# Interleaving the per-group output combine (gather, gate, multiply, store) with the last block's C stage in the shared walk on all engines

A Trainium2 kernel in raw Bass, reviewed for correctness before it was run.

## The reference

~~~python
import numpy as np
import jax
import jax.numpy as jnp
def _softmax(x, axis=-1):
    return jax.nn.softmax(x, axis=axis)
def _gelu(x):
    return jax.nn.gelu(x, approximate=True)
def _silu(x):
    return jax.nn.silu(x)
def _sigmoid(x):
    return jax.nn.sigmoid(x)
def _layernorm(x, axis=-1, eps=1e-05):
    m = jnp.mean(x, axis=axis, keepdims=True)
    v = jnp.var(x, axis=axis, keepdims=True)
    return (x - m) / jnp.sqrt(v + eps)
def _scatter_add(tgt, idx, src, axis=0):
    return tgt.at[idx].add(src)
def _segment_sum(src, seg, n):
    return jax.ops.segment_sum(src, seg, n)
kernel_name = 'mk_recurrent_d1_jaxref_r4_6bab86'
def setup_inputs(seed: int=0):
    np.random.seed(seed)
    _w = jnp.asarray
    def _L0_attn_setup():
        import jax, jax.numpy as jnp
        import numpy as np
        EPS = 1.1920929e-07
        def rmsnorm(x):
            return x * jax.lax.rsqrt(jnp.mean(x * x, axis=-1, keepdims=True) + EPS)
        def mamba_mixer(x, in_proj_w, conv_w, conv_b, x_proj_w, dt_proj_w, dt_proj_b, A_log, D, out_proj_w):
            B_, L, _ = x.shape
            d_inner, d_conv = conv_w.shape
            d_state = A_log.shape[1]
            dt_rank = dt_proj_w.shape[1]
            xz = x @ in_proj_w.T
            xp, z = jnp.split(xz, 2, axis=-1)
            xpad = jnp.pad(xp, ((0, 0), (d_conv - 1, 0), (0, 0)))
            xc = sum((xpad[:, k:k + L, :] * conv_w[:, k] for k in range(d_conv))) + conv_b
            xc = jax.nn.silu(xc)
            x_dbl = xc @ x_proj_w.T
            dt = jax.nn.softplus(x_dbl[..., :dt_rank] @ dt_proj_w.T + dt_proj_b)
            Bm = x_dbl[..., dt_rank:dt_rank + d_state]
            Cm = x_dbl[..., dt_rank + d_state:]
            A = -jnp.exp(A_log)
            def step(h, ts):
                dt_t, B_t, C_t, u_t = ts
                dA = jnp.exp(dt_t[..., None] * A)
                h = h * dA + (dt_t * u_t)[..., None] * B_t[:, None, :]
                y = jnp.einsum('bds,bs->bd', h, C_t)
                return (h, y)
            h0 = jnp.zeros((B_, d_inner, d_state), x.dtype)
            xs = (dt.transpose(1, 0, 2), Bm.transpose(1, 0, 2), Cm.transpose(1, 0, 2), xc.transpose(1, 0, 2))
            _, ys = jax.lax.scan(step, h0, xs)
            y = ys.transpose(1, 0, 2) + xc * D
            y = y * jax.nn.silu(z)
            return y @ out_proj_w.T
        key = jax.random.key(seed)
        ks = jax.random.split(key, 8)
        B, L, d_model = (2, 1024, 256)
        d_state, d_conv, expand = (16, 4, 2)
        d_inner = expand * d_model
        dt_rank = d_model // 16
        s = 0.02
        return {'x': jax.random.normal(ks[0], (B, L, d_model), jnp.float32), 'in_proj_w': jax.random.normal(ks[1], (2 * d_inner, d_model), jnp.float32) * s, 'conv_w': jax.random.normal(ks[2], (d_inner, d_conv), jnp.float32) * 0.2, 'conv_b': jnp.zeros((d_inner,), jnp.float32), 'x_proj_w': jax.random.normal(ks[3], (dt_rank + 2 * d_state, d_inner), jnp.float32) * s, 'dt_proj_w': jax.random.normal(ks[4], (d_inner, dt_rank), jnp.float32) * dt_rank ** (-0.5), 'dt_proj_b': jnp.full((d_inner,), -4.6, jnp.float32), 'A_log': jnp.log(jnp.broadcast_to(jnp.arange(1, d_state + 1, dtype=jnp.float32), (d_inner, d_state))), 'D': jnp.ones((d_inner,), jnp.float32), 'out_proj_w': jax.random.normal(ks[5], (d_model, d_inner), jnp.float32) * s, 'mlp_w1': jax.random.normal(ks[6], (4 * d_model, d_model), jnp.float32) * s, 'mlp_w2': jax.random.normal(ks[7], (d_model, 4 * d_model), jnp.float32) * s}
    _L0_attn_in = _L0_attn_setup()
    def _L0_ffn_setup():
        import jax, jax.numpy as jnp
        import numpy as np
        B, S, D, H, E = (2, 512, 256, 1024, 8)
        TOP_K = 2
        key = jax.random.key(seed)
        ks = jax.random.split(key, 5)
        scale = 0.02
        return {'x': jax.random.normal(ks[0], (B, S, D), dtype=jnp.float32), 'gate_w': jax.random.normal(ks[1], (D, E), dtype=jnp.float32) * scale, 'gate_b': jnp.zeros((E,), dtype=jnp.float32), 'w1': jax.random.normal(ks[2], (E, D, H), dtype=jnp.float32) * scale, 'b1': jnp.zeros((E, H), dtype=jnp.float32), 'w2': jax.random.normal(ks[3], (E, H, D), dtype=jnp.float32) * scale, 'b2': jnp.zeros((E, D), dtype=jnp.float32)}
    _L0_ffn_in = _L0_ffn_setup()
    _d = {'L0_attn_x': _L0_attn_in['x'], 'L0_attn_in_proj_w': _L0_attn_in['in_proj_w'], 'L0_attn_conv_w': _L0_attn_in['conv_w'], 'L0_attn_conv_b': _L0_attn_in['conv_b'], 'L0_attn_x_proj_w': _L0_attn_in['x_proj_w'], 'L0_attn_dt_proj_w': _L0_attn_in['dt_proj_w'], 'L0_attn_dt_proj_b': _L0_attn_in['dt_proj_b'], 'L0_attn_A_log': _L0_attn_in['A_log'], 'L0_attn_D': _L0_attn_in['D'], 'L0_attn_out_proj_w': _L0_attn_in['out_proj_w'], 'L0_attn_mlp_w1': _L0_attn_in['mlp_w1'], 'L0_attn_mlp_w2': _L0_attn_in['mlp_w2'], 'L0_ffn_gate_w': _L0_ffn_in['gate_w'], 'L0_ffn_gate_b': _L0_ffn_in['gate_b'], 'L0_ffn_w1': _L0_ffn_in['w1'], 'L0_ffn_b1': _L0_ffn_in['b1'], 'L0_ffn_w2': _L0_ffn_in['w2'], 'L0_ffn_b2': _L0_ffn_in['b2']}
    _x0 = _d['L0_attn_x']
    _d['L0_attn_x'] = jax.random.normal(jax.random.fold_in(jax.random.key(seed), 1), (2, 2048, 256), dtype=_x0.dtype)
    del _x0
    return _d
def reference(L0_attn_x, L0_attn_in_proj_w, L0_attn_conv_w, L0_attn_conv_b, L0_attn_x_proj_w, L0_attn_dt_proj_w, L0_attn_dt_proj_b, L0_attn_A_log, L0_attn_D, L0_attn_out_proj_w, L0_attn_mlp_w1, L0_attn_mlp_w2, L0_ffn_gate_w, L0_ffn_gate_b, L0_ffn_w1, L0_ffn_b1, L0_ffn_w2, L0_ffn_b2):
    def _L0_attn_ref(x, in_proj_w, conv_w, conv_b, x_proj_w, dt_proj_w, dt_proj_b, A_log, D, out_proj_w, mlp_w1, mlp_w2):
        import jax, jax.numpy as jnp
        import numpy as np
        EPS = 1.1920929e-07
        def rmsnorm(x):
            return x * jax.lax.rsqrt(jnp.mean(x * x, axis=-1, keepdims=True) + EPS)
        def mamba_mixer(x, in_proj_w, conv_w, conv_b, x_proj_w, dt_proj_w, dt_proj_b, A_log, D, out_proj_w):
            B_, L, _ = x.shape
            d_inner, d_conv = conv_w.shape
            d_state = A_log.shape[1]
            dt_rank = dt_proj_w.shape[1]
            xz = x @ in_proj_w.T
            xp, z = jnp.split(xz, 2, axis=-1)
            xpad = jnp.pad(xp, ((0, 0), (d_conv - 1, 0), (0, 0)))
            xc = sum((xpad[:, k:k + L, :] * conv_w[:, k] for k in range(d_conv))) + conv_b
            xc = jax.nn.silu(xc)
            x_dbl = xc @ x_proj_w.T
            dt = jax.nn.softplus(x_dbl[..., :dt_rank] @ dt_proj_w.T + dt_proj_b)
            Bm = x_dbl[..., dt_rank:dt_rank + d_state]
            Cm = x_dbl[..., dt_rank + d_state:]
            A = -jnp.exp(A_log)
            def step(h, ts):
                dt_t, B_t, C_t, u_t = ts
                dA = jnp.exp(dt_t[..., None] * A)
                h = h * dA + (dt_t * u_t)[..., None] * B_t[:, None, :]
                y = jnp.einsum('bds,bs->bd', h, C_t)
                return (h, y)
            h0 = jnp.zeros((B_, d_inner, d_state), x.dtype)
            xs = (dt.transpose(1, 0, 2), Bm.transpose(1, 0, 2), Cm.transpose(1, 0, 2), xc.transpose(1, 0, 2))
            _, ys = jax.lax.scan(step, h0, xs)
            y = ys.transpose(1, 0, 2) + xc * D
            y = y * jax.nn.silu(z)
            return y @ out_proj_w.T
        x = x + mamba_mixer(rmsnorm(x), in_proj_w, conv_w, conv_b, x_proj_w, dt_proj_w, dt_proj_b, A_log, D, out_proj_w)
        x = x + jax.nn.silu(rmsnorm(x) @ mlp_w1.T) @ mlp_w2.T
        return x
    def _L0_ffn_ref(x, gate_w, gate_b, w1, b1, w2, b2):
        import jax, jax.numpy as jnp
        import numpy as np
        B, S, D, H, E = (2, 512, 256, 1024, 8)
        TOP_K = 2
        gate_logits = jnp.einsum('bsd,de->bse', x, gate_w) + gate_b
        gate_weights = jax.nn.softmax(gate_logits, axis=-1)
        topk_values, topk_indices = jax.lax.top_k(gate_weights, TOP_K)
        hidden = jax.nn.relu(jnp.einsum('bsd,edh->bseh', x, w1) + b1)
        expert_out = jnp.einsum('bseh,ehd->bsed', hidden, w2) + b2
        sel = jnp.take_along_axis(expert_out, topk_indices[..., None], axis=2)
        return jnp.sum(topk_values[..., None] * sel, axis=2)
    x = L0_attn_x
    xn = _layernorm(x, axis=-1)
    s = _L0_attn_ref(xn, L0_attn_in_proj_w, L0_attn_conv_w, L0_attn_conv_b, L0_attn_x_proj_w, L0_attn_dt_proj_w, L0_attn_dt_proj_b, L0_attn_A_log, L0_attn_D, L0_attn_out_proj_w, L0_attn_mlp_w1, L0_attn_mlp_w2)
    g = _silu(_L0_ffn_ref(xn, L0_ffn_gate_w, L0_ffn_gate_b, L0_ffn_w1, L0_ffn_b1, L0_ffn_w2, L0_ffn_b2))
    x = x + s * g
    return x
_drawn_inputs = setup_inputs
def setup_inputs(seed=0):
    import zlib
    import numpy as np
    out = dict(_drawn_inputs(seed))
    spreads = {'L0_attn_conv_b': (0.0, 0.1),
     'L0_attn_dt_proj_b': (-4.599999904632568, 0.2),
     'L0_attn_D': (1.0, 0.2),
     'L0_ffn_gate_b': (0.0, 0.1),
     'L0_ffn_b1': (0.0, 0.1),
     'L0_ffn_b2': (0.0, 0.1)}
    factors = {}
    for name, (base, spread) in spreads.items():
        noise = np.random.default_rng([zlib.crc32(name.encode()), seed]).standard_normal(out[name].shape)
        drawn = base * np.exp(spread * noise) if base else spread * noise
        out[name] = jnp.asarray(drawn.astype(out[name].dtype))
    for name, factor in factors.items():
        out[name] = (out[name] * factor).astype(out[name].dtype)
    return out
~~~

## The kernel before

This version passed the check below.

Parts that the change does not touch are left out, as marked.

~~~python
from contextlib import ExitStack
import concourse.bass as bass
from concourse import mybir
F32 = mybir.dt.float32
I32 = mybir.dt.int32
ALU = mybir.AluOpType
ACT = mybir.ActivationFunctionType
AX_X = mybir.AxisListType.X
P = 128
BATCH, SEQ, DM = 2, 2048, 256
DI = 2 * DM
NS = 16
RK = 16
XD = RK + 2 * NS
TAPS = 4
NE, HID = 8, 1024
BT = 512
NB = BATCH * SEQ // BT
NT = BT // P
AT = NB * NT
KC = DM // P
DC = DI // P
HC = HID // P
SLOTS = 256
TILES = (2 * BATCH * SEQ + NE * (SLOTS - 1)) // SLOTS
ZTILES = TILES + 1
LN_EPS = 1e-5
RMS_EPS = 1.1920929e-07
P_CONVW = 0
P_CONVB = P_CONVW + DC * TAPS
P_DTB = P_CONVB + DC
P_D = P_DTB + DC
P_ALOG = P_D + DC
P_GATE = P_ALOG + NS * DC
P_XPROJ = P_GATE + KC * NE
P_END = P_XPROJ + DC * XD
W1_COLS = KC * HID + HC
A_USES = ["TR0", "TR1", "IN0", "IN1", "IN2", "IN3", "XD0", "XD1", "DT0", "DT1", "DT2", "DT3"]
C_USES = (["Z%d" % c for c in range(DC)] + ["OUT0", "OUT1", "T10", "T11"]
          + [w % q for q in range(2) for w in ("M1%d0", "M1%d1", "M1%d2", "M1%d3", "M2%d0", "M2%d1")])
M_USES = ["UP0", "UP1", "UP2", "UP3", "MT", "DN0", "DN1"]
PRE_C = NB * KC
PRE_M = 4
PER_BODY = 6
FIRST_BODY = 1
assert PER_BODY * (NB - 1 - FIRST_BODY) < TILES <= PER_BODY * (NB - FIRST_BODY)
assert PRE_C % 2 == 0 and len(A_USES) % 2 == 0 and len(C_USES) % 2 == 0 and PER_BODY * len(M_USES) % 2 == 0
A_WORK = {"LOADX": 0, "XR": 8, "TR0": 12, "TR1": 13, "HALO": 14, "IN0": 15, "IN1": 17, "IN2": 19, "IN3": 21,
          "CV0": 24, "SL0": 28, "CV1": 29, "SL1": 33, "CV2": 34, "SL2": 38, "CV3": 39, "SL3": 43, "HKEEP": 43,
          "XD0": 45, "XD1": 47, "BOUT": 48, "DT0": 50, "DT1": 51, "DT2": 52, "DT3": 53, "SP": 54, "DT": 57, "DTU": 59}
C_WORK = (["LOADN"] + ["Z%d" % c for c in range(DC)]
          + ["OUT0", "OUT1", "RMS", "NORM", "T10", "T11"]
          + [w % q for q in range(2) for w in ("M1%d0", "M1%d1", "M1%d2", "M1%d3", "M2%d0", "M2%d1")] + ["STORE"])
M_WORK = ["UP0", "UP1", "UP2", "UP3", "MT", "DN0", "DN1", "NEXT"]
COST = {"UP": 4, "MT": 1, "DN": 8, "TR": 1, "IN": 4, "XD": 4, "DT": 2, "Z": 4, "OU": 8, "T1": 1,
        "M1": 4, "M2": 8}
def cost(name):
    if name in ("DT", "DTU"):
        return 0
    return COST.get(name[:2], COST.get(name[:1], 0))
DELAY = {"LOADN": 0, "RMS": 12, "NORM": 12, "T11": 4, "OUT1": 4, "Z3": 4}
def spread(work, first, last):
    weight = [cost(w) + DELAY.get(w, 0) + C_WAIT for w in work]
    return {i: [w for k, w in enumerate(work) if first + sum(weight[:k]) * (last - first) // sum(weight) == i]
            for i in range(first, last)}
def fill(work, n, others, limit):
    work = list(work)
    total = sum(cost(w) for w, t in work) + sum(others)
    slots, done = {}, 0
    for i in range(n):
        done += others[i]
        slots[i] = []
        while work and (i == n - 1 or (done + cost(work[0][0]) / 2 < total * (i + 1) / n
                                       and sum(cost(w) > 0 for w, t in slots[i]) < limit)):
            done += cost(work[0][0])
            slots[i].append(work.pop(0))
    return slots
C_START, C_END, C_WAIT = 4, 56, 1
LIMIT = 2
OWN_DBU = (3,)
OWN_HC = (3,)
LATER = {"act": {"M": 1, "C": 1, "A": 1}, "dve": {"Y": 3, "M": 1, "C": 1, "A": 1}, "pool": {"Y": 2}}
def schedule(with_c, with_a, tiles, later):
    n = NS * DC
    work = {"C": spread(C_WORK, C_START, C_END) if with_c else {},
            "A": {i: [w for w in A_WORK if A_WORK[w] == i] for i in range(n)} if with_a else {}}
    work["M"] = fill([(w, t) for t in range(tiles) for w in M_WORK], n,
                     [sum(cost(w) for k in "CA" for w in work[k].get(i, [])) for i in range(n)], LIMIT)
    order = []
    for i in range(n + 2):
        if i < n:
            order.append(("S", "SCAN", (i // DC, i % DC)))
        for kind in ("Y", "M", "C", "A"):
            j = i - later.get(kind, 0)
            if kind == "Y" and i < n:
                order.append(("Y", "ADD", (j // DC, j % DC)))
            elif kind == "M":
                order += [("M", w, t) for w, t in work["M"].get(j, [])]
            elif kind in ("C", "A"):
                order += [(kind, w, None) for w in work[kind].get(j, [])]
        if i % DC == DC - 1 and i < n:
            order.append(("S", "KEEP", (i // DC, None)))
    return order
def mamba_moe(nc, x, params, weights, w_dt, moe1, moe2, moe_b2, gate_b, mlp, out, bc_rows, xn_rows, s_rows,
              slot_x, slot_y):
    with ExitStack() as ctx:
        def sb(name, shape, dtype=F32):
            return ctx.enter_context(nc.sbuf_tensor(name, shape, dtype))
        def sem(name):
            return ctx.enter_context(nc.semaphore(name))
# ... lines 111 to 165 left out
        AE = AT * NE
# ... lines 167 to 170 left out
        EARLY, GATEB, RED, CNT, COUNTS, NTILE, ENDS, BASE, STEPS, TI, EF = 0, 64, 72, 104, 112, 240, 248, 256, 264, 280, 328
# ... lines 172 to 185 left out
        decay = ctx.enter_context(nc.psum_tensor("decay", [P, 2, BT], F32))
        aa = ctx.enter_context(nc.psum_tensor("aa", [P, 2, 512], F32))
        ac = ctx.enter_context(nc.psum_tensor("ac", [P, 2, 512], F32))
        mo = ctx.enter_context(nc.psum_tensor("mo", [P, 2, 512], F32))
# ... lines 190 to 255 left out
        xn_t = xn_rows.rearrange("(m p t) d -> m p (t d)", p=P, t=NT)
        s_t = s_rows.rearrange("(m p t) d -> m p (t d)", p=P, t=NT)
        slot_x_t = slot_x.rearrange("(i p r) d -> i p (r d)", p=P, r=2)
        slot_y_t = slot_y.rearrange("(i p r) d -> i p (r d)", p=P, r=2)
        def x1T(m, p):
            if isinstance(m, int) and m == NB - 1:
                return xpad[:, 0:KC, 0:BT]
            return dt[:, p, 0:KC, :]
        def flat3(ap):
            return ap.rearrange("p t d -> p (t d)")
        def before_a(m):
            return m * (len(A_USES) // 2)
# ... lines 268 to 271 left out
        def wait_formed(eng, own, sems, m, s, chunks):
            for sem_, made in ((sems[0], [c for c in range(DC) if c not in own]), (sems[1], list(own))):
                wanted = [i for i, c in enumerate(made) if c in chunks]
                if wanted:
                    if len(chunks) > 1 and sem_ is sems[1]:
# ... lines 277 to 290 left out
        def walk(eng, do, later={}):
            def body(n, p, with_c, with_a, tiles):
                for kind, name, i in schedule(with_c, with_a, tiles, later):
                    if kind == "S":
                        do(kind, name, i, n, p)
                    elif kind == "Y" and i[0] >= 0:
                        do(kind, name, i, n, p)
                    elif kind == "Y" and with_c:
                        do(kind, name, (NS + i[0], i[1]), n - 1, 1 - p)
                    elif kind == "C":
                        do(kind, name, i, n - 1, 1 - p)
                    elif kind == "A":
                        do(kind, name, i, n + 1, 1 - p)
                    elif kind == "M":
                        do(kind, name, i, n, p)
            for name in A_WORK:
                do("A", name, None, 0, 0)
            body(0, 0, False, True, 0)
            do("M", "START", None, 0, 0)
            with eng.Fori(0, (NB - 2) // 2) as i:
                body(i * 2 + 1, 1, True, True, PER_BODY)
                body(i * 2 + 2, 0, True, True, PER_BODY)
            body(NB - 1, 1, True, False, TILES - PER_BODY * (NB - 1 - FIRST_BODY))
            for k in range(NS * DC - later.get("Y", 0), NS * DC):
                do("Y", "ADD", (k // DC, k % DC), NB - 1, 1)
            for name in C_WORK:
                do("C", name, None, NB - 1, 1)
        CONSTS = 14
        STATS = 2 * NB + 5
        AE = AT * NE
        neg_a = par[:, P_ALOG:P_ALOG + NS * DC]
        def x_dst(g):
            return xn_all[:, g * NT:(g + 1) * NT, :]
        def is_last_tile(m, i):
            return int(isinstance(m, int) and (m - FIRST_BODY) * PER_BODY + i == TILES - 1)
        def store(sp, g):
            sp.wait_ge(d_ready, g + 1)
            sp.dma_start(out_t[g // 2, g % 2], sx[:, g % 2, 0]).then_inc(stored[g % 2], 16)
        def finish(dve, g):
            b = g % 2
            dve.wait_ge(d_gate, g + 1)
            dve.wait_ge(sx_in[b], 32 * (g // 2 + 1))
            nc.vector.tensor_tensor(sx[:, b, 0], sx[:, b, 0], gy[:, b, 0], ALU.mult).then_inc(d_prod, 1)
            dve.wait_ge(d_prod, g + 1)
            nc.vector.tensor_tensor(sx[:, b, 0], sx[:, b, 0], sx[:, b, 1], ALU.add).then_inc(d_ready, 1)
        block = ctx.enter_context(nc.Block())
        @block.sync
        def _(sp):
            sp.dma_start(x_dst(0), x_t[0, 0]).then_inc(x_in[0], 16)
            sp.dma_start(par[:, :], params).then_inc(params_in, 16)
            for g in range(1, NB):
                sp.dma_start(x_dst(g), x_t[g // 2, g % 2]).then_inc(x_in[g], 16)
            sp.dma_start(gateb, gate_b.partition_broadcast(P)).then_inc(params_in, 16)
            sp.dma_start(wts[:, :], weights).then_inc(params_in, 16)
# ... lines 345 to 351 left out
            for g in range(NB):
                sp.wait_ge(xn_ready, g * NT + NT)
                sp.dma_start(xn_t[g], flat3(xn_all[:, g * NT:(g + 1) * NT, :])).then_inc(xn_out, 16)
            sp.wait_ge(xn_out, 16 * NB)
            def load_first(i):
                apart(sp)
                e = sp.value_load(eid[0:1, bass.ds(i, 1)], min_val=0, max_val=NE - 1)
                sp.dma_start(w1[:, :], moe1[bass.ds(e, 1)].rearrange("a p n -> p (a n)")).then_inc(w1_in, 16)
            def load_second(i):
                apart(sp)
                e = sp.value_load(eid[0:1, bass.ds(i, 1)], min_val=0, max_val=NE - 1)
                sp.dma_start(w2[:, :, :].rearrange("p k n -> p (k n)"),
                             moe2[bass.ds(e, 1)].rearrange("a p n -> p (a n)")).then_inc(w2_in, 16)
                sp.dma_start(b2row[:, :], moe_b2[bass.ds(e, 1)]).then_inc(w2_in, 16)
            def load_rows(i, slot):
                sp.dma_start(xs[:, slot, :, :].rearrange("p r d -> p (r d)"),
                             slot_x_t[bass.ds(i, 1)].rearrange("a p n -> p (a n)")).then_inc(xs_in[slot], 16)
            def load_b(m, s):
                sp.dma_start(bb[:, s % 2, :], bc_rows[bass.ds(m * (2 * NS) + s, 1), :].rearrange("a t -> (a t)")
                             .partition_broadcast(P)).then_inc(bb_in[s % 2], 16)
            def load_c(m, s):
                if s >= 2 or not (isinstance(m, int) and m == 0):
                    wait_hc(sp, m, s - 2, range(DC))
                    apart(sp)
                sp.dma_start(cb[:, s % 2, :], bc_rows[bass.ds(m * (2 * NS) + (NS + s), 1), :].rearrange("a t -> (a t)")
                             .partition_broadcast(P)).then_inc(cb_in[s % 2], 16)
            def do(kind, name, i, m, p):
# ... lines 379 to 395 left out
                        apart(sp)
                        load_b(m, s + 1)
                elif kind == "A" and name == "LOADX":
                    if not (isinstance(m, int) and m == 0):
                        full(sp, aa_full, before_a(m - 1), A_USES.index("TR1"))
                    sp.dma_start(flat3(xa[:, :, :]), xn_t[bass.ds(m, 1)].rearrange("a p n -> p (a n)")).then_inc(xa_in, 16)
                elif kind == "C" and name == "LOADN":
                    sp.wait_ge(s_out, m * 16 + 16)
                    if isinstance(m, int) is False or m == 0:
                        sp.wait_ge(routed, 2)
                    sp.dma_start(flat3(x1[:, :, :]), xn_t[bass.ds(m, 1)].rearrange("a p n -> p (a n)")).then_inc(x1_in, 16)
                elif kind == "C" and name == "STORE":
                    read_out(sp, ac_free, before_c(m), C_USES.index("M210"))
                    read_out(sp, ac_free, before_c(m), C_USES.index("M211"))
                    sp.dma_start(s_t[bass.ds(m, 1)].rearrange("a p n -> p (a n)"), flat3(x1[:, :, :])).then_inc(s_out, 16)
                elif kind == "M":
                    if name == "START":
                        sp.wait_ge(scattered, 16 * 2 * AT)
                        load_first(0)
                        load_rows(0, 0)
                        load_second(0)
                        load_rows(1, 1)
                        return
                    tile = (m - FIRST_BODY) * PER_BODY + i
                    last = isinstance(m, int) and tile == TILES - 1
                    if name == "MT" and not last:
                        read_out(sp, mo_free, before_m(m), i * len(M_USES) + M_USES.index("UP3"))
                        load_first(tile + 1)
                    elif name == "NEXT" and not last:
                        full(sp, mo_full, before_m(m), i * len(M_USES) + M_USES.index("DN1"))
                        load_second(tile + 1)
                        if not (isinstance(m, int) and tile == TILES - 2):
                            load_rows(tile + 2, i % 2)
            walk(sp, do)
            for g in range(NB):
                if g == 0:
                    sp.wait_ge(scanned, NB * NS * DC + DC)
                    sp.wait_ge(s_out, 16 + 16 * (NB - 1))
                if g == NB - 1:
                    sp.wait_ge(s_out, 16 + 16 * NB)
                if g >= 2:
                    sp.wait_ge(stored[g % 2], 16 * (g // 2))
                sp.dma_start(flat3(sx[:, g % 2, 0]), s_t[g]).then_inc(sx_in[g % 2], 16)
                sp.dma_start(sx[:, g % 2, 1], x_t[g // 2, g % 2]).then_inc(sx_in[g % 2], 16)
                if g >= 1:
                    store(sp, g - 1)
            store(sp, NB - 1)
            for b in range(2):
                sp.wait_ge(stored[b], 16 * NB // 2)
                sp.wait_ge(ys_out[b], 16 * ((TILES + 1 - b) // 2) + 16)
        @block.gpsimd
        def _(pool):
            def iota(dst, pattern, cm=0):
                nc.gpsimd.iota(dst, pattern, base=0, channel_multiplier=cm,
                               allow_small_or_imprecise_dtypes=True).then_inc(consts, 1)
            nc.gpsimd.memset(ident[:, :], 0.0).then_inc(consts, 1)
            nc.gpsimd.memset(below[:, :], 0.0).then_inc(consts, 1)
            nc.gpsimd.memset(earlier, 0.0).then_inc(consts, 1)
            nc.gpsimd.memset(seg, 1.0).then_inc(consts, 1)
            pool.wait_ge(consts, 4)
            nc.gpsimd.affine_select(out=ident[:, :], in_=ident[:, :], compare_op=ALU.not_equal, fill=1.0,
                                    base=0, pattern=[[-1, P]], channel_multiplier=1).then_inc(consts, 1)
# ... lines 458 to 469 left out
            def scatter(j):
                for k in range(2):
                    pool.indirect_dma_start(
                        out=slot_x, out_offset=bass.IndirectOffsetOnAxis(ap=slots[:, k, j:j + 1], axis=0),
                        in_=xn_all[:, j, :], in_offset=None).then_inc(scattered, 16)
            def do(kind, name, i, m, p):
                if kind == "S" and name == "SCAN":
                    s, c = i
                    first = isinstance(m, int) and m == 0
                    if first and s == 0 and c == 0:
                        pool.wait_ge(routed, 2)
                        pool.wait_ge(zero_out, 16 * (ZTILES * SLOTS * DM // (2048 * P)))
                        for j in range(AT):
                            scatter(j)
                    if s == 0 and c == 0:
                        pool.wait_ge(dtu_ready, m + 1)
                    if c == 0:
                        pool.wait_ge(bb_in[s % 2], m * (NS * 8) + (s // 2 * 16 + 16))
                    if c in OWN_DBU:
                        return
                    pool.wait_ge(scanned, m * (NS * DC) + (s * DC + c + 1))
                    nc.gpsimd.tensor_tensor(dbu[:, c, :], dtu[:, p, c, :], bb[:, s % 2, :],
                                            ALU.mult).then_inc(dbu_ready, 1)
                elif kind == "Y":
                    s, c = i
                    if c == 0:
                        pool.wait_ge(cb_in[s % 2], m * (NS * 8) + (s // 2 * 16 + 16))
                        apart(pool)
                    if c in OWN_HC:
                        return
                    pool.wait_ge(scanned, m * (NS * DC) + (s * DC + c + 1 + DC))
                    pool.wait_ge(y_added, m * (NS * DC) + (s * DC + c + 1))
                    nc.gpsimd.tensor_tensor(hxc[:, c % 2, :], h[:, s % 2, c, :], cb[:, s % 2, :],
                                            ALU.mult).then_inc(hc_ready, 1)
            walk(pool, do, LATER["pool"])
            for g in range(NB):
                if g == 0:
                    pool.wait_ge(scanned, NB * NS * DC + DC)
                    for b in range(2):
                        pool.wait_ge(ys_out[b], 16 * ((TILES + 1 - b) // 2) + 16)
                if g >= 2:
                    pool.wait_ge(d_prod, g - 1)
                for t in range(NT):
                    for k in range(2):
                        pool.indirect_dma_start(
                            out=gy[:, g % 2, k, t, :], out_offset=None, in_=slot_y,
                            in_offset=bass.IndirectOffsetOnAxis(ap=slots[:, k, g * NT + t:g * NT + t + 1], axis=0)
                        ).then_inc(gathered[g % 2], 16)
        @block.scalar
        def _(act):
            act.wait_ge(params_in, 64)
            nc.scalar.activation(neg_a, neg_a, ACT.Exp).then_inc(neg_a_ready, 1)
            act.wait_ge(neg_a_ready, 1)
            nc.scalar.mul(neg_a, neg_a, -1.0).then_inc(neg_a_ready, 1)
            act.wait_ge(stats, STATS)
            nc.scalar.activation(roots[:, :, :], roots[:, :, :], ACT.Sqrt).then_inc(ln_root, 1)
            for g in range(NB):
                for k in range(KC):
                    u = g * KC + k
                    full(act, ac_full, 0, u)
                    nc.scalar.copy(xrT[:, g % 2, k, :], ac[:, u % 2, :]).then_inc(ac_free[u % 2], 1)
            act.wait_ge(router, 3)
            nc.scalar.activation(lg, lg, ACT.Exp).then_inc(router_exp, 1)
            def do(kind, name, i, m, p):
                if kind == "S" and name == "SCAN":
                    s, c = i
                    if s == 0 and c == 0:
                        act.wait_ge(dt_ready, m + 1)
                        act.wait_ge(neg_a_ready, 2)
                    act.wait_ge(scanned, m * (NS * DC) + (s * DC + c + 1 + 2))
                    nc.scalar.activation(decay[:, c % 2, :], dt[:, p, c, :], ACT.Exp,
                                         scale=par[:, P_ALOG + s * DC + c:P_ALOG + s * DC + c + 1]).then_inc(decay_ready, 1)
                elif kind == "A":
# ... lines 543 to 566 left out
                    elif name == "BOUT":
                        read_out(act, aa_free, b, A_USES.index("XD0"))
                        read_out(act, aa_free, b, A_USES.index("XD1"))
                        act.dma_start(bc_rows[bass.ds(m * (2 * NS), 2 * NS), :], xdT[RK:XD, :]).then_inc(b_out, 16)
                    elif name[:2] == "DT" and len(name) == 3 and name[2] != "U":
                        c = int(name[2])
# ... lines 573 to 587 left out
                    if name[0] == "Z":
                        u = C_USES.index(name)
                        full(act, ac_full, b, u)
                        nc.scalar.activation(th[:, u % 2, :], ac[:, u % 2, :], ACT.Tanh, scale=0.5).then_inc(z_tanh, 1)
                    elif name == "RMS":
                        act.wait_ge(rms, m * 6 + 6)
                        nc.scalar.activation(croot[:, :], croot[:, :], ACT.Sqrt).then_inc(c_root, 1)
                    elif name[:2] == "T1":
                        u = C_USES.index(name)
                        full(act, ac_full, b, u)
                        nc.scalar.copy(x1T(m, p)[:, int(name[2]), :], ac[:, u % 2, :]).then_inc(ac_free[u % 2], 1)
                    elif name[:2] == "M1":
                        u = C_USES.index(name)
                        full(act, ac_full, b, u)
                        nc.scalar.activation(th[:, u % 2, :], ac[:, u % 2, :], ACT.Tanh, scale=0.5).then_inc(m_tanh, 1)
                elif kind == "M":
                    if name == "START":
                        for r in range(2):
                            full(act, mo_full, 0, 2 + r)
                            nc.scalar.copy(xsT[:, :, r:SLOTS:2], mo[:, r, 0:KC * P].rearrange("p (k t) -> p k t", k=KC)
                                           ).then_inc(mo_free[r], 1)
                        return
                    b = before_m(m)
                    if name[:2] == "UP":
                        pair = int(name[2])
                        u = i * len(M_USES) + M_USES.index(name)
                        full(act, mo_full, b, u)
                        for j in range(2):
                            hc = 2 * pair + j
                            last = nc.scalar.activation(hid[:, 0, hc, :], mo[:, u % 2, j * SLOTS:(j + 1) * SLOTS],
                                                        ACT.Relu, bias=w1[:, KC * HID + hc:KC * HID + hc + 1])
# ... lines 619 to 624 left out
                        nc.scalar.copy(xsT[:, :, :].rearrange("p k (t r) -> p k r t", r=2),
                                       mo[:, u % 2, :].rearrange("p (k r t) -> p k r t", k=KC, r=2)).then_inc(mo_free[u % 2], 1)
                    elif name[:2] == "DN":
                        r = int(name[2])
                        u = i * len(M_USES) + M_USES.index(name) - is_last_tile(m, i)
                        if r == 0:
                            act.wait_ge(ys_out[i % 2], (m - FIRST_BODY) * (16 * PER_BODY // 2) + (i // 2 * 16 + 16))
                        full(act, mo_full, b, u)
                        nc.scalar.copy(ys[:, i % 2, r, :], mo[:, u % 2, 0:DM]).then_inc(mo_free[u % 2], 1)
                        if r == 1:
                            tile = (m - FIRST_BODY) * PER_BODY + i
                            read_out(act, mo_free, b, u)
                            act.dma_start(slot_y_t[bass.ds(tile, 1)].rearrange("a p n -> p (a n)"),
                                          ys[:, i % 2, :, :].rearrange("p r d -> p (r d)")).then_inc(ys_out[i % 2], 16)
            walk(act, do, LATER["act"])
            for g in range(NB):
                act.wait_ge(gathered[g % 2], 16 * 2 * NT * (g // 2 + 1))
                for t in range(NT):
                    j = g * NT + t
                    last = nc.scalar.mul(gy[:, g % 2, 0, t, :], gy[:, g % 2, 0, t, :], gates[:, 0, j:j + 1])
                last.then_inc(d_scaled, 1)
                act.wait_ge(d_mixed, g + 1)
                nc.scalar.activation(gy[:, g % 2, 0], gy[:, g % 2, 0], ACT.Silu).then_inc(d_gate, 1)
        @block.tensor
        def _(pe):
            pe.wait_ge(params_in, 64)
            pe.wait_ge(consts, CONSTS)
            for g in range(NB):
                pe.wait_ge(xn_ready, g * NT + NT)
                for k in range(KC):
                    u = g * KC + k
                    free(pe, ac_free, 0, u)
                    for j in range(NT):
                        last = pe.transpose(ac[:, u % 2, j * P:j * P + P], xn_all[:, g * NT + j, k * P:k * P + P], ident[:, :])
                    last.then_inc(ac_full[u % 2], 1)
                for k in range(KC):
                    read_out(pe, ac_free, 0, g * KC + k)
                for j in range(NT):
# ... lines 663 to 674 left out
            def transposes(dst, pieces):
                for j, src in enumerate(pieces):
                    last = pe.transpose(dst[:, j * P:j * P + P], src, ident[:, :])
                return last
            def do(kind, name, i, m, p):
                if kind == "A" and name in A_USES:
                    u = A_USES.index(name)
# ... lines 682 to 804 left out
        def _(dve):
# ... lines 806 to 809 left out
            dve.wait_ge(consts, CONSTS)
            nc.vector.tensor_scalar(par[:, P_CONVW:P_DTB], par[:, P_CONVW:P_DTB], 0.5, None, ALU.mult).then_inc(halved, 1)
            for g in range(NB):
                dve.wait_ge(x_in[g], 16)
# ... lines 814 to 821 left out
            dve.wait_ge(stats, n)
            nc.vector.tensor_scalar(ms[:, :], mv[:, :, 1], LN_EPS, None, ALU.add).then_inc(stats, 1)
            dve.wait_ge(stats, n + 1)
            nc.vector.reciprocal(roots[:, 0, :], ms[:, :]).then_inc(stats, 1)
            dve.wait_ge(stats, n + 2)
            nc.vector.tensor_tensor(ms[:, :], mv[:, :, 1], roots[:, 0, :], ALU.mult).then_inc(stats, 1)
            dve.wait_ge(stats, n + 3)
            nc.vector.tensor_scalar(ms[:, :], ms[:, :], RMS_EPS, None, ALU.add).then_inc(stats, 1)
            dve.wait_ge(stats, n + 4)
            nc.vector.reciprocal(roots[:, 1, :], ms[:, :]).then_inc(stats, 1)
# ... lines 832 to 904 left out
            dve.sem_inc(routed, 1)
            def do(kind, name, i, m, p):
                if kind == "S" and name == "SCAN":
                    s, c = i
# ... lines 909 to 916 left out
                    nc.vector.tensor_tensor_scan(h[:, s % 2, c, :], decay[:, c % 2, :], dbu[:, c, :],
                                                 carry[:, p, s * DC + c:s * DC + c + 1], ALU.mult, ALU.add
                                                 ).then_inc(scanned, 1)
                    if c + 1 in OWN_DBU:
                        if s == 0 and c + 1 == OWN_DBU[0]:
                            dve.wait_ge(dtu_ready, m + 1)
                            apart(dve)
                        if c + 1 == OWN_DBU[0]:
                            dve.wait_ge(bb_in[s % 2], m * (NS * 8) + (s // 2 * 16 + 16))
                            apart(dve)
                        dve.wait_ge(scanned, m * (NS * DC) + (s * DC + c + 2))
                        nc.vector.tensor_tensor(dbu[:, c + 1, :], dtu[:, p, c + 1, :], bb[:, s % 2, :],
                                                ALU.mult).then_inc(own_dbu_ready, 1)
                elif kind == "S":
                    s = i[0]
                    dve.wait_ge(scanned, m * (NS * DC) + (s * DC + DC + DC))
                    nc.vector.tensor_copy(carry[:, p, s * DC:s * DC + DC], h[:, s % 2, :, BT - 1]).then_inc(carried, 1)
                elif kind == "Y":
# ... lines 935 to 943 left out
                    if c + 1 in OWN_HC:
                        if c + 1 == OWN_HC[0]:
                            dve.wait_ge(cb_in[s % 2], m * (NS * 8) + (s // 2 * 16 + 16))
                            apart(dve)
                        dve.wait_ge(scanned, m * (NS * DC) + (s * DC + c + 2 + DC))
                        apart(dve)
                        dve.wait_ge(y_added, m * (NS * DC) + (s * DC + c + 2))
# ... lines 951 to 992 left out
                elif kind == "C":
# ... lines 994 to 1014 left out
                    elif name == "RMS":
# ... lines 1016 to 1029 left out
                        dve.wait_ge(rms, m * 6 + 4)
                        nc.vector.tensor_scalar(cms[:, :], cms[:, :], RMS_EPS, None, ALU.add).then_inc(rms, 1)
                        dve.wait_ge(rms, m * 6 + 5)
                        nc.vector.reciprocal(croot[:, :], cms[:, :]).then_inc(rms, 1)
                    elif name == "NORM":
                        dve.wait_ge(c_root, m + 1)
                        for t in range(NT):
                            last = nc.vector.tensor_scalar(xb[:, t, :], x1[:, t, :], croot[:, t:t + 1], None, ALU.mult)
                        last.then_inc(x1r_ready, 1)
                    elif name[:2] == "M1":
                        q, pair = int(name[2]), int(name[3])
                        u = C_USES.index(name)
                        if q == 0 and pair == 0:
                            dve.wait_ge(scattered, 16 * 2 * AT)
                        dve.wait_ge(m_tanh, m * HC + (q * (HC // 2) + pair + 1))
                        nc.vector.scalar_tensor_tensor(
                            out=hid[:, 1, 2 * pair:2 * pair + 2, :].rearrange("p r t -> p (r t)"), in0=th[:, u % 2, :],
                            scalar=1.0, in1=ac[:, u % 2, :], op0=ALU.add, op1=ALU.mult).then_inc(ac_free[u % 2], 1)
                    elif name[:2] == "M2":
                        q, r = int(name[2]), int(name[3])
                        u = C_USES.index(name)
                        full(dve, ac_full, b, u)
                        nc.vector.scalar_tensor_tensor(out=x1[:, 2 * q + r, :], in0=ac[:, u % 2, 0:DM], scalar=0.5,
                                                       in1=x1[:, 2 * q + r, :], op0=ALU.mult, op1=ALU.add
                                                       ).then_inc(ac_free[u % 2], 1)
            walk(dve, do, LATER["dve"])
            for g in range(NB):
                b = g % 2
                dve.wait_ge(d_scaled, g + 1)
                for t in range(NT):
                    j = g * NT + t
                    last = nc.vector.scalar_tensor_tensor(out=gy[:, b, 0, t, :], in0=gy[:, b, 1, t, :],
                                                          scalar=gates[:, 1, j:j + 1], in1=gy[:, b, 0, t, :],
                                                          op0=ALU.mult, op1=ALU.add)
                last.then_inc(d_mixed, 1)
                if g >= 1:
                    finish(dve, g - 1)
            finish(dve, NB - 1)
def kernel(**inputs):
    import numpy as np
    import concourse.bacc as bacc
    from concourse.bass_utils import run_bass_kernel_spmd
    def a(name):
        return np.asarray(inputs[name])
    def rows(m):
        k = m.shape[0] // P
        return m.reshape(k, P, -1).transpose(1, 0, 2).reshape(P, -1)
    arrays = {
        "x": a("L0_attn_x").reshape(BATCH * SEQ, DM),
        "params": np.concatenate([
            rows(a("L0_attn_conv_w")), rows(a("L0_attn_conv_b").reshape(DI, 1)), rows(a("L0_attn_dt_proj_b").reshape(DI, 1)),
            rows(a("L0_attn_D").reshape(DI, 1)), a("L0_attn_A_log").reshape(DC, P, NS).transpose(1, 2, 0).reshape(P, -1),
            rows(a("L0_ffn_gate_w")), rows(a("L0_attn_x_proj_w").T)], axis=1),
        "weights": np.concatenate([rows(a("L0_attn_in_proj_w").T), rows(a("L0_attn_out_proj_w").T)], axis=1),
        "w_dt": a("L0_attn_dt_proj_w").T,
        "moe1": np.stack([np.concatenate([rows(a("L0_ffn_w1")[e]), rows(a("L0_ffn_b1")[e].reshape(HID, 1))], axis=1)
                          for e in range(NE)]),
        "moe2": np.stack([rows(a("L0_ffn_w2")[e]) for e in range(NE)]),
        "moe_b2": a("L0_ffn_b2"),
        "gate_b": a("L0_ffn_gate_b"),
        "mlp": np.concatenate([rows(a("L0_attn_mlp_w1").T), rows(a("L0_attn_mlp_w2").T)], axis=1),
    }
    arrays = {k: np.ascontiguousarray(v) for k, v in arrays.items()}
    nc = bacc.Bacc("TRN2", target_bir_lowering=False, num_devices=1)
    args = [nc.dram_tensor(k, v.shape, F32, kind="ExternalInput").ap() for k, v in arrays.items()]
    out = nc.dram_tensor("out", (BATCH * SEQ, DM), F32, kind="ExternalOutput").ap()
    def scratch(name, shape):
        return nc.dram_tensor(name, shape, F32, kind="Internal").ap()
    mamba_moe(nc, *args, out, scratch("bc_rows", (NB * 2 * NS, BT)), scratch("xn_rows", (BATCH * SEQ, DM)),
              scratch("s_rows", (BATCH * SEQ, DM)), scratch("slot_x", (ZTILES * SLOTS, DM)),
              scratch("slot_y", (TILES * SLOTS, DM)))
    r = run_bass_kernel_spmd(nc, [arrays], core_ids=[0])
    return r.results[0]["out"].reshape(BATCH, SEQ, DM)
~~~

## The change

The final combine used to run as a separate loop over the NB groups after `walk` on SP, Pool, ACT and DVE. The change makes each group a "D" step inside `walk`, placed between the C steps of the last block by the table `D_AFTER`, with the last group issued after the loop. Groups whose `s_rows` are already stored can then be combined while the last block's projections and MLP are still running. Each step's instructions and semaphore waits are kept as they were.

~~~diff
--- before.py
+++ after.py
@@ -50,8 +50,9 @@
           "XD0": 45, "XD1": 47, "BOUT": 48, "DT0": 50, "DT1": 51, "DT2": 52, "DT3": 53, "SP": 54, "DT": 57, "DTU": 59}
 C_WORK = (["LOADN"] + ["Z%d" % c for c in range(DC)]
           + ["OUT0", "OUT1", "RMS", "NORM", "T10", "T11"]
           + [w % q for q in range(2) for w in ("M1%d0", "M1%d1", "M1%d2", "M1%d3", "M2%d0", "M2%d1")] + ["STORE"])
+D_AFTER = {5 + 4 * g: (g,) for g in range(NB - 1)}
 M_WORK = ["UP0", "UP1", "UP2", "UP3", "MT", "DN0", "DN1", "NEXT"]
 COST = {"UP": 4, "MT": 1, "DN": 8, "TR": 1, "IN": 4, "XD": 4, "DT": 2, "Z": 4, "OU": 8, "T1": 1,
         "M1": 4, "M2": 8}
 def cost(name):
@@ -312,10 +313,13 @@
                 body(i * 2 + 2, 0, True, True, PER_BODY)
             body(NB - 1, 1, True, False, TILES - PER_BODY * (NB - 1 - FIRST_BODY))
             for k in range(NS * DC - later.get("Y", 0), NS * DC):
                 do("Y", "ADD", (k // DC, k % DC), NB - 1, 1)
-            for name in C_WORK:
+            for k, name in enumerate(C_WORK):
                 do("C", name, None, NB - 1, 1)
+                for g in D_AFTER.get(k, ()):
+                    do("D", None, g, None, None)
+            do("D", None, NB - 1, None, None)
         CONSTS = 14
         STATS = 2 * NB + 5
         AE = AT * NE
         neg_a = par[:, P_ALOG:P_ALOG + NS * DC]
@@ -407,8 +411,21 @@
                 elif kind == "C" and name == "STORE":
                     read_out(sp, ac_free, before_c(m), C_USES.index("M210"))
                     read_out(sp, ac_free, before_c(m), C_USES.index("M211"))
                     sp.dma_start(s_t[bass.ds(m, 1)].rearrange("a p n -> p (a n)"), flat3(x1[:, :, :])).then_inc(s_out, 16)
+                elif kind == "D":
+                    g = i
+                    if g == 0:
+                        sp.wait_ge(scanned, NB * NS * DC + DC)
+                        sp.wait_ge(s_out, 16 + 16 * (NB - 1))
+                    if g == NB - 1:
+                        sp.wait_ge(s_out, 16 + 16 * NB)
+                    if g >= 2:
+                        sp.wait_ge(stored[g % 2], 16 * (g // 2))
+                    sp.dma_start(flat3(sx[:, g % 2, 0]), s_t[g]).then_inc(sx_in[g % 2], 16)
+                    sp.dma_start(sx[:, g % 2, 1], x_t[g // 2, g % 2]).then_inc(sx_in[g % 2], 16)
+                    if g >= 1:
+                        store(sp, g - 1)
                 elif kind == "M":
                     if name == "START":
                         sp.wait_ge(scattered, 16 * 2 * AT)
                         load_first(0)
@@ -426,20 +443,8 @@
                         load_second(tile + 1)
                         if not (isinstance(m, int) and tile == TILES - 2):
                             load_rows(tile + 2, i % 2)
             walk(sp, do)
-            for g in range(NB):
-                if g == 0:
-                    sp.wait_ge(scanned, NB * NS * DC + DC)
-                    sp.wait_ge(s_out, 16 + 16 * (NB - 1))
-                if g == NB - 1:
-                    sp.wait_ge(s_out, 16 + 16 * NB)
-                if g >= 2:
-                    sp.wait_ge(stored[g % 2], 16 * (g // 2))
-                sp.dma_start(flat3(sx[:, g % 2, 0]), s_t[g]).then_inc(sx_in[g % 2], 16)
-                sp.dma_start(sx[:, g % 2, 1], x_t[g // 2, g % 2]).then_inc(sx_in[g % 2], 16)
-                if g >= 1:
-                    store(sp, g - 1)
             store(sp, NB - 1)
             for b in range(2):
                 sp.wait_ge(stored[b], 16 * NB // 2)
                 sp.wait_ge(ys_out[b], 16 * ((TILES + 1 - b) // 2) + 16)
@@ -500,22 +505,23 @@
                     pool.wait_ge(scanned, m * (NS * DC) + (s * DC + c + 1 + DC))
                     pool.wait_ge(y_added, m * (NS * DC) + (s * DC + c + 1))
                     nc.gpsimd.tensor_tensor(hxc[:, c % 2, :], h[:, s % 2, c, :], cb[:, s % 2, :],
                                             ALU.mult).then_inc(hc_ready, 1)
+                elif kind == "D":
+                    g = i
+                    if g == 0:
+                        pool.wait_ge(scanned, NB * NS * DC + DC)
+                        for b in range(2):
+                            pool.wait_ge(ys_out[b], 16 * ((TILES + 1 - b) // 2) + 16)
+                    if g >= 2:
+                        pool.wait_ge(d_prod, g - 1)
+                    for t in range(NT):
+                        for k in range(2):
+                            pool.indirect_dma_start(
+                                out=gy[:, g % 2, k, t, :], out_offset=None, in_=slot_y,
+                                in_offset=bass.IndirectOffsetOnAxis(ap=slots[:, k, g * NT + t:g * NT + t + 1], axis=0)
+                            ).then_inc(gathered[g % 2], 16)
             walk(pool, do, LATER["pool"])
-            for g in range(NB):
-                if g == 0:
-                    pool.wait_ge(scanned, NB * NS * DC + DC)
-                    for b in range(2):
-                        pool.wait_ge(ys_out[b], 16 * ((TILES + 1 - b) // 2) + 16)
-                if g >= 2:
-                    pool.wait_ge(d_prod, g - 1)
-                for t in range(NT):
-                    for k in range(2):
-                        pool.indirect_dma_start(
-                            out=gy[:, g % 2, k, t, :], out_offset=None, in_=slot_y,
-                            in_offset=bass.IndirectOffsetOnAxis(ap=slots[:, k, g * NT + t:g * NT + t + 1], axis=0)
-                        ).then_inc(gathered[g % 2], 16)
         @block.scalar
         def _(act):
             act.wait_ge(params_in, 64)
             nc.scalar.activation(neg_a, neg_a, ACT.Exp).then_inc(neg_a_ready, 1)
@@ -599,8 +605,17 @@
                     elif name[:2] == "M1":
                         u = C_USES.index(name)
                         full(act, ac_full, b, u)
                         nc.scalar.activation(th[:, u % 2, :], ac[:, u % 2, :], ACT.Tanh, scale=0.5).then_inc(m_tanh, 1)
+                elif kind == "D":
+                    g = i
+                    act.wait_ge(gathered[g % 2], 16 * 2 * NT * (g // 2 + 1))
+                    for t in range(NT):
+                        j = g * NT + t
+                        last = nc.scalar.mul(gy[:, g % 2, 0, t, :], gy[:, g % 2, 0, t, :], gates[:, 0, j:j + 1])
+                    last.then_inc(d_scaled, 1)
+                    act.wait_ge(d_mixed, g + 1)
+                    nc.scalar.activation(gy[:, g % 2, 0], gy[:, g % 2, 0], ACT.Silu).then_inc(d_gate, 1)
                 elif kind == "M":
                     if name == "START":
                         for r in range(2):
                             full(act, mo_full, 0, 2 + r)
@@ -636,16 +651,8 @@
                             read_out(act, mo_free, b, u)
                             act.dma_start(slot_y_t[bass.ds(tile, 1)].rearrange("a p n -> p (a n)"),
                                           ys[:, i % 2, :, :].rearrange("p r d -> p (r d)")).then_inc(ys_out[i % 2], 16)
             walk(act, do, LATER["act"])
-            for g in range(NB):
-                act.wait_ge(gathered[g % 2], 16 * 2 * NT * (g // 2 + 1))
-                for t in range(NT):
-                    j = g * NT + t
-                    last = nc.scalar.mul(gy[:, g % 2, 0, t, :], gy[:, g % 2, 0, t, :], gates[:, 0, j:j + 1])
-                last.then_inc(d_scaled, 1)
-                act.wait_ge(d_mixed, g + 1)
-                nc.scalar.activation(gy[:, g % 2, 0], gy[:, g % 2, 0], ACT.Silu).then_inc(d_gate, 1)
         @block.tensor
         def _(pe):
             pe.wait_ge(params_in, 64)
             pe.wait_ge(consts, CONSTS)
@@ -1051,20 +1058,21 @@
                         full(dve, ac_full, b, u)
                         nc.vector.scalar_tensor_tensor(out=x1[:, 2 * q + r, :], in0=ac[:, u % 2, 0:DM], scalar=0.5,
                                                        in1=x1[:, 2 * q + r, :], op0=ALU.mult, op1=ALU.add
                                                        ).then_inc(ac_free[u % 2], 1)
+                elif kind == "D":
+                    g = i
+                    b = g % 2
+                    dve.wait_ge(d_scaled, g + 1)
+                    for t in range(NT):
+                        j = g * NT + t
+                        last = nc.vector.scalar_tensor_tensor(out=gy[:, b, 0, t, :], in0=gy[:, b, 1, t, :],
+                                                              scalar=gates[:, 1, j:j + 1], in1=gy[:, b, 0, t, :],
+                                                              op0=ALU.mult, op1=ALU.add)
+                    last.then_inc(d_mixed, 1)
+                    if g >= 1:
+                        finish(dve, g - 1)
             walk(dve, do, LATER["dve"])
-            for g in range(NB):
-                b = g % 2
-                dve.wait_ge(d_scaled, g + 1)
-                for t in range(NT):
-                    j = g * NT + t
-                    last = nc.vector.scalar_tensor_tensor(out=gy[:, b, 0, t, :], in0=gy[:, b, 1, t, :],
-                                                          scalar=gates[:, 1, j:j + 1], in1=gy[:, b, 0, t, :],
-                                                          op0=ALU.mult, op1=ALU.add)
-                last.then_inc(d_mixed, 1)
-                if g >= 1:
-                    finish(dve, g - 1)
             finish(dve, NB - 1)
 def kernel(**inputs):
     import numpy as np
     import concourse.bacc as bacc
~~~

## The check

The check is the build for the chip, then a run in the instruction-level simulator with its race detector on. The run must end, and the outputs must be finite and agree with the reference within bounds. The ways it can end:

A. it passes
B. a data race: two accesses to the same memory (SBUF, PSUM or DRAM) that nothing orders, a PSUM bank conflict among them
C. a semaphore race: a wait that different increments can meet, or an increment or clear that is not ordered with a wait and can change what the wait sees
D. deadlock or hang: instructions wait on each other for ever, whether the build finds the cycle, the simulator stops, or the run times out
E. NaN or inf turns up in an output or on the way
F. wrong values: finite, but they differ from the reference by more than the check allows
G. a read of memory that was never written or still holds another tile's data, or an access out of bounds
H. the build refuses the kernel: no space, an operand or instruction that the hardware rules do not allow, or a check of the builder such as low-precision accumulation
I. the chip stops the program with an error

## The review, before the run

**Which D steps are emitted (least trusted place).** With DC = 4, `C_WORK` holds LOADN (index 0), Z0–Z3 (1–4), OUT0 and OUT1 (5, 6), RMS (7), NORM (8), T10 and T11 (9, 10), twelve M1/M2 steps (11–22) and STORE (23). That is 24 entries.

NB = 4096 // 512 = 8, so `D_AFTER = {5 + 4 * g: (g,) for g in range(NB - 1)}` has the keys 5, 9, 13, 17, 21, 25 and 29. The loop `for k, name in enumerate(C_WORK)` stops at k = 23, and `D_AFTER.get(k, ())` never sees 25 or 29. After the loop comes only `do("D", None, NB - 1, None, None)`. The emitted groups are 0, 1, 2, 3, 4 and 7; groups 5 and 6 are dropped on every engine. No assert compares the keys with the length of `C_WORK`.

**Counts at D7.** The waits are absolute and assume that all groups ran.
- SP: `sp.wait_ge(stored[g % 2], 16 * (g // 2))` is `stored[1] >= 48`. `store(sp, g - 1)` has run for groups 0, 1, 2 and 3, so `stored[1]` has 16 from group 1 and 16 from group 3, which is 32. `store(6)` and `store(7)` come later on the same queue.
- Pool: `pool.wait_ge(d_prod, g - 1)` needs 6. `finish` has run for groups 0–3, so `d_prod` is 4.
- ACT: `gathered[1] >= 16 * 2 * NT * 4 = 512`. Groups 1 and 3 gave 128 each, so it stands at 256.
- DVE: `d_scaled >= 8`. ACT has given five increments.

DVE cannot reach `finish(6)` until ACT scales group 7. ACT needs Pool's gather, and Pool needs two more `d_prod` increments, which only DVE's `finish` makes. No one else increments these semaphores, so four engines stop for ever.

**Order before that point.** D0–D4 make progress.
- ACT's D0 waits for `d_mixed`, which DVE gives in its own D0 after the same C step. DVE's D0 waits for `d_scaled`, which ACT gives before that wait.
- The gathers need `ys_out`, whose stores ACT issued earlier, during the M work.
- D1 on DVE runs `finish(0)`. It needs `d_gate >= 1` from ACT's D0 and `sx_in[0] >= 32` from SP's D0.
- SP's D1 issues its loads before `store(0)` waits on `d_ready`, so `finish(1)` in D2 is fed. The same holds up to D4, and SP then reaches STORE.

**Buffers.**
- `gy[g % 2]` is rewritten only after `d_prod >= g - 1`, which is the finish of group g − 2. Pool has no C branch, so its gathers start at the same point as before.
- `sx[g % 2]` is reloaded only after `stored[g % 2]`.
- SP now issues the first `sx` loads before the last block's STORE. If `sx` shares memory with something C still uses, that would be a race. The layout is in omitted lines. The retained `scanned` wait for all 516 scans suggests scan buffers, and `x1T` already moves to `xpad` for the last block. This is a smaller risk.
- `s_t[0]` to `s_t[6]` are covered by `s_out >= 128`. Group 7 waits for 144, and STORE precedes D7 on SP.

**Dispatch.** The visible `do` functions test `kind` before they use `name`, so `name=None` looks harmless on these four engines. PE's branches are mostly omitted, but the visible one tests `kind == "A"` first. No PE work is needed for D.

**Numerics, shapes and operand rules.** The instructions are copied unchanged and the table indexing uses the same g. Rows of groups 5 and 6 would never be written, but the run cannot get far enough to compare them.

Chances: A 2%, B 3%, C 1%, D 91%, E 0.5%, F 1%, G 1%, H 0.5%, I 0%.

Forecast: D

## The result

The version deadlocked.

~~~text
DeadlockException: Deadlock detected!
simulate(): machine quiescent with 14 timeline(s) still parked — deadlock:
  core 0 I-11784: parked on SemWait { wait: SyncWait { sync_type: semaphore, id: 177, ant_name: Some("d_scaled"), wait_mode: sem_ge_imm, wait_value: Some(8), wait_reg: None }, receive_overhead_ns: 7 }
  core 0 I-11785: parked on DeviceAcquire { device: Engine { engine: DVE, component: WAIT_STAGE }, role: OTHER, parts: DeviceParts { mask: 65535, mode: 0 } }
  core 0 I-11786: parked on DeviceAcquire { device: Engine { engine: DVE, component: WAIT_STAGE }, role: OTHER, parts: DeviceParts { mask: 65535, mode: 0 } }
  core 0 I-11787: parked on DeviceAcquire { device: Engine { engine: DVE, component: WAIT_STAGE }, role: OTHER, parts: DeviceParts { mask: 65535, mode: 0 } }
  core 0 I-11789: parked on DeviceAcquire { device: Engine { engine: DVE, component: WAIT_STAGE }, role: OTHER, parts: DeviceParts { mask: 65535, mode: 0 } }
  core 0 I-11800: parked on DeviceAcquire { device: Engine { engine: Activation, component: WAIT_STAGE }, role: OTHER, parts: DeviceParts { mask: 65535, mode: 0 } }
  core 0 I-11806: parked on SemWait { wait: SyncWait { sync_type: semaphore, id: 97, ant_name: Some("barrier_Pool_Activation_PE_DVE_SP_release"), wait_mode: sem_ge_imm, wait_value: Some(1), wait_reg: None }, receive_overhead_ns: 12 }
  core 0 I-2068: parked on SemWait { wait: SyncWait { sync_type: semaphore, id: 183, ant_name: Some("stored1"), wait_mode: sem_ge_imm, wait_value: Some(48), wait_reg: None }, receive_overhead_ns: 0 }
  core 0 I-3842: parked on SemWait { wait: SyncWait { sync_type: semaphore, id: 180, ant_name: Some("d_prod"), wait_mode: sem_ge_imm, wait_value: Some(6), wait_reg: None }, receive_overhead_ns: 8 }
  core 0 I-5642: parked on SemWait { wait: SyncWait { sync_type: semaphore, id: 174, ant_name: Some("gathered1"), wait_mode: sem_ge_imm, wait_value: Some(512), wait_reg: None }, receive_overhead_ns: 8 }
  core 0 I-5643: parked on DeviceAcquire { device: Engine { engine: Activation, component: WAIT_STAGE }, role: OTHER, parts: DeviceParts { mask: 65535, mode: 0 } }
  core 0 I-5644: parked on DeviceAcquire { device: Engine { engine: Activation, component: WAIT_STAGE }, role: OTHER, parts: DeviceParts { mask: 65535, mode: 0 } }
  core 0 I-5645: parked on DeviceAcquire { device: Engine { engine: Activation, component: WAIT_STAGE }, role: OTHER, parts: DeviceParts { mask: 65535, mode: 0 } }
  core 0 I-5647: parked on DeviceAcquire { device: Engine { engine: Activation, component: WAIT_STAGE }, role: OTHER, parts: DeviceParts { mask: 65535, mode: 0 } }
[cut]
~~~

## The repair

A later version passed the same check. Against the failing version:

~~~diff
--- before.py
+++ after.py
@@ -45,19 +45,19 @@
 FIRST_BODY = 1
 assert PER_BODY * (NB - 1 - FIRST_BODY) < TILES <= PER_BODY * (NB - FIRST_BODY)
 assert PRE_C % 2 == 0 and len(A_USES) % 2 == 0 and len(C_USES) % 2 == 0 and PER_BODY * len(M_USES) % 2 == 0
 A_WORK = {"LOADX": 0, "XR": 8, "TR0": 12, "TR1": 13, "HALO": 14, "IN0": 15, "IN1": 17, "IN2": 19, "IN3": 21,
           "CV0": 24, "SL0": 28, "CV1": 29, "SL1": 33, "CV2": 34, "SL2": 38, "CV3": 39, "SL3": 43, "HKEEP": 43,
           "XD0": 45, "XD1": 47, "BOUT": 48, "DT0": 50, "DT1": 51, "DT2": 52, "DT3": 53, "SP": 54, "DT": 57, "DTU": 59}
 C_WORK = (["LOADN"] + ["Z%d" % c for c in range(DC)]
           + ["OUT0", "OUT1", "RMS", "NORM", "T10", "T11"]
           + [w % q for q in range(2) for w in ("M1%d0", "M1%d1", "M1%d2", "M1%d3", "M2%d0", "M2%d1")] + ["STORE"])
-D_AFTER = {5 + 4 * g: (g,) for g in range(NB - 1)}
+D_AFTER = {4 + 3 * g: (g,) for g in range(NB - 1)}
 M_WORK = ["UP0", "UP1", "UP2", "UP3", "MT", "DN0", "DN1", "NEXT"]
 COST = {"UP": 4, "MT": 1, "DN": 8, "TR": 1, "IN": 4, "XD": 4, "DT": 2, "Z": 4, "OU": 8, "T1": 1,
         "M1": 4, "M2": 8}
 def cost(name):
     if name in ("DT", "DTU"):
         return 0
     return COST.get(name[:2], COST.get(name[:1], 0))
 DELAY = {"LOADN": 0, "RMS": 12, "NORM": 12, "T11": 4, "OUT1": 4, "Z3": 4}
 def spread(work, first, last):
@@ -74,19 +74,19 @@
         while work and (i == n - 1 or (done + cost(work[0][0]) / 2 < total * (i + 1) / n
                                        and sum(cost(w) > 0 for w, t in slots[i]) < limit)):
             done += cost(work[0][0])
             slots[i].append(work.pop(0))
     return slots
 C_START, C_END, C_WAIT = 4, 56, 1
 LIMIT = 2
 OWN_DBU = (3,)
 OWN_HC = (3,)
-LATER = {"act": {"M": 1, "C": 1, "A": 1}, "dve": {"Y": 3, "M": 1, "C": 1, "A": 1}, "pool": {"Y": 2}}
+LATER = {"act": {"M": 1, "C": 1, "A": 1}, "dve": {"Y": 3, "M": 1, "C": 1, "A": 0}, "pool": {"Y": 2}}
 def schedule(with_c, with_a, tiles, later):
     n = NS * DC
     work = {"C": spread(C_WORK, C_START, C_END) if with_c else {},
             "A": {i: [w for w in A_WORK if A_WORK[w] == i] for i in range(n)} if with_a else {}}
     work["M"] = fill([(w, t) for t in range(tiles) for w in M_WORK], n,
                      [sum(cost(w) for k in "CA" for w in work[k].get(i, [])) for i in range(n)], LIMIT)
     order = []
     for i in range(n + 2):
         if i < n:
~~~

## Which parts matter

Each of these was run through the same check:

- only the part of the repair at lines 54 to 54 (from `D_AFTER = {5 + 4 * g: (g,) for g in range(NB - 1)}`) of the failing version: passed the check
- only the part of the repair at lines 83 to 83 (from `LATER = {"act": {"M": 1, "C": 1, "A": 1}, "dve": {"Y": 3, "M": 1, "C":`) of the failing version: deadlocked, as before

## Why

**The fault.** Two lines decide which groups are combined:

- `D_AFTER = {5 + 4 * g: (g,) for g in range(NB - 1)}`
- `for k, name in enumerate(C_WORK):` with `for g in D_AFTER.get(k, ()):` inside it

NB is 4096 // 512 = 8, so the keys are 5, 9, 13, 17, 21, 25 and 29. `C_WORK` has 1 + 4 + 6 + 12 + 1 = 24 entries, so k runs from 0 to 23. The keys 25 and 29, for groups 5 and 6, are never looked up, and `.get` raises nothing. The line after the loop adds group NB - 1 = 7. Every engine therefore walks groups 0, 1, 2, 3, 4, 7.

**How the message comes about.** The waits inside a D step are absolute counts that assume every earlier group has run. All four engines park in D7. NT is 4.

- **Pool.** `pool.wait_ge(d_prod, g - 1)` wants 6. `finish` is called for group g - 1 in D1 to D4, so `d_prod` stands at 4. The next increments come from `finish(6)` and `finish(7)` on DVE.
- **DVE.** In D7, `dve.wait_ge(d_scaled, g + 1)` stands before `finish(dve, g - 1)` and wants 8. ACT has given 5, one per group.
- **ACT.** In D7, the wait `16 * 2 * NT * (g // 2 + 1)` on `gathered[1]` is 512 and stands before the `d_scaled` increment. Groups 1 and 3 gave 128 each, so the value is 256. Pool issues group 7's gathers only after its own wait.
- **SP.** `sp.wait_ge(stored[g % 2], 16 * (g // 2))` wants `stored[1]` at 48. `store` has run for groups 0 to 3, which leaves 32. Its next stores, `store(6)` and `store(7)`, come later on SP itself.

This can be read as a ring: Pool waits for DVE, DVE for ACT, ACT for Pool. The shortage goes further than that. Over the whole program `d_scaled` gets only 6 increments against a wait for 8, and `gathered[1]` gets at most 384 against 512. No other order of the engines would release them.

The message shows these four waits: `d_scaled` with 8, `stored1` with 48, `d_prod` with 6 and `gathered1` with 512. The printed `WAIT_STAGE` entries name DVE and Activation, and they fit instructions queued behind the parked ones. The barrier wait's semaphore name lists all five engines, so that line does not say which one is parked there.

**The repair.** `D_AFTER = {4 + 3 * g: (g,) for g in range(NB - 1)}` gives the keys 4, 7, 10, 13, 16, 19 and 22, all below 24. All seven groups are emitted in order, and group 7 follows the loop.

At D7 Pool then finds `d_prod` able to reach 6 from `finish(0)` to `finish(5)`. `stored[1]` can reach 48 from `store(1)`, `store(3)` and `store(5)`. `gathered[1]` can reach 512, and `d_scaled` can reach 8. This cures the fault, because the missing work is put back and no wait is weakened. That line alone passed the check.

The `LATER` line, which sets DVE's `"A"` delay to 0, has nothing to do with the fault. Alone it deadlocked as before.

**Not settled.** The failing run stopped before any comparison of values. The `store` calls emitted are for groups 0 to 3, 6 and 7, so no store for groups 4 and 5 exists in the program, and `store(6)` would send the buffer that SP last loaded for group 4; this follows from the code but was not run. The repaired table still has no guard that its keys fit `C_WORK`.

## On a chip

The fault would do harm on a chip: the same counts cannot be reached there, so the kernel would hang, and no store is issued for the output rows of groups 4 to 7. This rests on the increments counted in the code and on the Trainium skill's page "Debugging Trainium Hangs", which names an unsatisfiable set of semaphore waits as a cause of hangs; no chip run is shown.

## The review in hindsight

The review was right. The deciding step was to write out both ranges, the length of `C_WORK` (24) and the keys of `D_AFTER` up to 29, and to conclude "groups 5 and 6 are dropped on every engine". It then put numbers on D7 for each engine. All four wait values (48, 6, 512 and 8) stand in the tool's message.

One step is looser than the code allows. "DVE cannot reach `finish(6)` until ACT scales group 7" suggests that one more increment from ACT would free DVE. ACT's group 7 would bring `d_scaled` only to 6, and the wait is for 8. The shortage is in the totals, and this is stronger than the ring described.

A second slip is harmless. The review speaks of "all 516 scans", but the walk emits 8 bodies of 64 scans, which is 512; the other DC counts in that wait do not come from the scans shown in the walk. A third is the sentence "Rows of groups 5 and 6 would never be written": each D step stores the group before it, so the groups with no `store` call are 4 and 5, while `store(6)` is emitted in D7. It does not affect the forecast.

## What to carry to other kernels

When a plain loop over groups becomes a lookup table keyed by positions in another list, list every key and compare the largest with the list's length, since an entry whose key the loop never reaches is dropped without an error. Then total each semaphore's increments over the steps really emitted and compare them with the largest absolute wait. A skipped group can leave later waits whose absolute counts include it short, on any engine that shares the table. An assert that every group is emitted exactly once would turn this into a build-time error (not run).
